# A change to a kernel

A Trainium2 kernel in raw Bass. Each change is traced through the code before it is run; then its result is given, and at the end why.

## The inputs

The reference program's inputs, by name, type and shape:

~~~text
x: float32 [12500, 64]
src: int32 [400000]
dst: int32 [400000]
edge_attr_32: float32 [400000, 32]
L0_gnn_u: float32 [16, 32]
L0_gnn_W1: float32 [192, 64]
L0_gnn_b1: float32 [64]
L0_gnn_W2: float32 [160, 64]
L0_gnn_b2: float32 [64]
L1_gnn_W1: float32 [64, 64]
L1_gnn_b1: float32 [64]
L1_gnn_We1: float32 [32, 64]
L1_gnn_be1: float32 [64]
L1_gnn_bias1: float32 [64]
L1_gnn_W2: float32 [64, 64]
L1_gnn_b2: float32 [64]
L1_gnn_We2: float32 [32, 64]
L1_gnn_be2: float32 [64]
L1_gnn_bias2: float32 [64]
L1_gnn_g1: float32 [64]
L1_gnn_beta1: float32 [64]
L1_gnn_g2: float32 [64]
L1_gnn_beta2: float32 [64]
~~~

## The kernel

This version passes the check below. Parts that the changes do not touch are left out, as marked.

~~~python
import concourse.bass as bass
from concourse import mybir
from contextlib import ExitStack
N, E, P, F, C, G = 12500, 400000, 128, 64, 32, 32
TILES = E // P
S = 5
STEPS = TILES // S
RING = 4
HEAD = 1 + RING
ITERS = (STEPS - HEAD) // RING
assert STEPS == HEAD + ITERS * RING
USES = [len(range(u, STEPS, RING)) for u in range(RING)]
NB = -(-N // P)
NPAD = NB * P
GB = 7
NG = NB // GB
# ... lines 17 to 33 stand in the diff
    ctx = ExitStack()
    with ctx:
        def sb(name, shape, dt=fp32):
            return ctx.enter_context(nc.sbuf_tensor(name, shape, dt))
        def ps(name, shape):
            return ctx.enter_context(nc.psum_tensor(name, shape, fp32))
        def sem(name):
            return ctx.enter_context(nc.semaphore(name))
        def dram(name, shape, dt=fp32):
# ... lines 43 to 58 stand in the diff
        wrap = sb("wrap", [P, P])
        ones = sb("ones", [P, P])
# ... lines 61 to 68 stand in the diff
        w_glob = [sb(f"w_glob{l}", [G + 1, F]) for l in range(2)]
# ... lines 70 to 76 left out
        first = sb("first", [P, NB + 1])
        last = sb("last", [P, NB])
        degree = sb("degree", [P, NB])
# ... lines 80 to 103 stand in the diff
        xflat = xn[:, :, :].rearrange("p b f -> p (b f)")
        tile_rows = xflat[:, 0:2 * GB * P].bitcast(i32).rearrange("p (h q e) -> p h q e", h=2, e=P)
        is_less = xflat[:, 2 * GB * P:3 * GB * P].rearrange("p (q e) -> p q e", e=P)
        xt = sb("xt", [F, 2, GB * P])
# ... lines 108 to 145 stand in the diff
        m14 = sb("m14", [P, 5, 2 * GB])
# ... lines 147 to 150 left out
        pre_ps = ps("pre_ps", [P, 2, 512])
        sum_ps = ps("sum_ps", [P, 4, 512])
        turn_ps = sum_ps[:, 2:4, :]
        out_ps = ps("out_ps", [P, 512])
        stat_ps = ps("stat_ps", [P, 512])
        turn = turn_ps.rearrange("p h n -> p (h n)")
        pre_wide = pre_ps[:, :, :].rearrange("p h n -> p (h n)")
# ... lines 158 to 160 left out
        xt_in = [sem(f"xt_in{h}") for h in range(2)]
# ... lines 162 to 174 stand in the diff
        act_step = sem("act_step")
# ... lines 176 to 181 left out
        first_known = sem("first_known")
# ... lines 183 to 222 stand in the diff
        cat_turned = [sem(f"cat_turned{l}") for l in range(3)]
# ... lines 224 to 249 left out
            def wait(self):
                self.engine.wait_ge(self.own, self.base + self.n)
            def link(self, ins):
                self.note(ins)
                self.wait()
        def loop(engine, times, body, count=None, per=None):
# ... lines 256 to 284 left out
            def loads(self, l, each=16):
                return (self.turn + l * USES[self.slot]) * each + each
            def pair_loads(self, l=0):
                return (self.turn + l * USES[self.pair]) * 16 + 16
        def pipeline(engine, body, lead=0, lag=0):
            for n in range(-lead, HEAD):
                body(Step(0, n))
            tail = -(-lead // RING) or 1
            with engine.Fori(1, ITERS + 1 - tail) as i:
                for j in range(1, RING + 1):
                    body(Step(i, j))
            for n in range(STEPS - tail * RING, STEPS + lag):
                body(Step(0, n))
        def wait(engine, on, value):
            if not isinstance(value, int) or value > 0:
                engine.wait_ge(on, value)
        def column(table, k):
            return table[:, bass.ds(k, 1)]
        def over(row, shape, axis):
            return row.unsqueeze(axis).to_broadcast(shape)
        block = ctx.enter_context(nc.Block())
        def wait_for_table(engine, l):
            if l == 0:
                engine.wait_ge(b_out[1], 16 * NG // 2)
            else:
                engine.wait_ge(table_out[l - 1], 16 * (NG, NG // 2)[l - 1])
# ... lines 311 to 320 stand in the diff
            sp.dma_start(tile_firsts[:, :], a["first_steps"].rearrange("(q c) -> q c", c=PER)).then_inc(firsts_in, 16)
            loads = [
# ... lines 323 to 354 left out
            sp.wait_ge(ab_kept, NG)
            store_b(sp, NG - 1)
            def load_index(m):
                sp.dma_start(index[:, m.slot:m.slot + m.both, :], a["src_steps"][bass.ds(m.number, m.both), :, :]
# ... lines 359 to 376 stand in the diff
            sp.wait_ge(pad_out, 16)
            for h in range(2):
                sp.wait_ge(b_out[h], 16 * NG // 2)
            for l in range(3):
                if l:
                    wait_for_table(sp, l)
                def steps(at, l=l):
                    m = at + 6
                    early = l == 0 and isinstance(m.number, int) and m.number < RING
                    if m.real and m.opens_pair and not early:
                        for u in range(2):
                            wait(sp, rows_in[l][m.slot + u], m.turn * (16 * S))
                        load_index(m)
                    m = at + 5
                    if l == 0 and m.real:
                        wait(sp, pre_done, m.number - RING + 1)
                        sp.reg_load(rank_regs, tile_ranks[:, bass.ds(m.number * S, S)])
                        for s in range(S):
# ... lines 395 to 400 stand in the diff
                        sp.dma_start(eat[:, m.slot:m.slot + m.both, :, :],
# ... lines 402 to 420 stand in the diff
                            if g >= 2:
# ... lines 422 to 424 left out
                        if g >= 2:
                            sp.wait_ge(x1_made, g - 1)
                            b0 = (g - 2) * GB
# ... lines 428 to 441 left out
            sp.dma_start(out[(NB - 1) * P:N, :], conv[0:REST, NB - 1, :]).then_inc(out_done, 16)
            sp.wait_ge(out_done, 16 * (NG // 2 + 1))
        @block.gpsimd
        def _(pool):
            for m in (tri, ident, before, shift, wrap, ones):
                nc.gpsimd.memset(m[:, :], 0.0 if m in (ident, shift, wrap) else 1.0).then_inc(pool_step, 1)
            nc.gpsimd.memset(unreal[:, :], -1.0).then_inc(pool_step, 1)
            exact = dict(allow_small_or_imprecise_dtypes=True)
# ... lines 450 to 460 stand in the diff
                                              (wrap, ALU.not_equal, 1.0, P - 1, 1, -1),
                                              (unreal, ALU.is_ge, 0.0, -REST, 1, 0)):
                nc.gpsimd.affine_select(out=m[:, :], in_=m[:, :], compare_op=op, fill=fill, base=base,
                                        pattern=[[st, P]], channel_multiplier=ch).then_inc(consts, 1)
            pool.wait_ge(tile_known, 1)
            dst_rows = a["dst_rows"]
            for g in range(NG):
                if g >= 2:
                    pool.wait_ge(rows_compared, g - 1)
                for q in range(GB):
                    b = g * GB + q
                    nc.gpsimd.indirect_dma_start(
                        tile_rows[:, g % 2, q, :], None, dst_rows[:, :],
                        bass.IndirectOffsetOnAxis(ap=tile_of[:, b:b + 1], axis=0)).then_inc(tile_rows_in[g % 2], 16)
            pool.wait_ge(place_known, 1)
            pool.wait_ge(ab_kept, NG)
            pool.wait_ge(term_low, NG)
            for b in range(NB):
# ... lines 479 to 489 stand in the diff
                def steps(at, l=l):
                    wait(pool, added if l == 0 else tile_summed[l],
                         (at.number - RING + 1) * (1 if l == 0 else S))
                    pool.wait_ge(index_in[at.pair], at.pair_loads(l))
                    pool.nop(nofuse=True)
                    for s in range(S):
                        to = message[:, at.slot, s, 0:F] if l == 1 else rows[:, at.slot, s, :]
                        nc.gpsimd.indirect_dma_start(
                            to, None, source_table[l][:, :],
# ... lines 499 to 514 stand in the diff
                        for q in range(GB):
                            nc.gpsimd.indirect_dma_start(
# ... lines 517 to 521 left out
        def _(pe):
# ... lines 523 to 545 left out
            pe.wait_ge(first_known, 1)
            mm(stat_ps[:, 0:NB], shift[:, :], first[:, 0:NB], start=True, stop=False)
            mm(stat_ps[:, 0:NB], wrap[:, :], first[:, 1:NB + 1], start=False, stop=True).then_inc(last_ps, 1)
# ... lines 549 to 628 stand in the diff
                        pe.wait_ge(cat_made[l], g + 1)
                        if not (peeled and h == 0):
                            pe.wait_ge(cat_t_made[l], g)
                        for q in range(GB):
                            one = nc.tensor.transpose(turn[0:CAT, q * P:(q + 1) * P], cat[:, h, q, :], ident[:, :])
                        one.then_inc(cat_turned[l], 1)
# ... lines 635 to 669 left out
        def _(act):
            copy = nc.scalar.copy
            for g in range(NG):
# ... lines 673 to 678 left out
                copy(terms_b[:, g * GB:(g + 1) * GB, 0:F], of[:, :, 0:F]).then_inc(term_high, 1)
                if g >= 2:
                    act.wait_ge(b_out[h], 16 * (g // 2))
                copy(b_rows[:, h, :, :], of[:, :, F:P]).then_inc(ab_kept, 1)
                act.wait_ge(term_rest, g + 1)
# ... lines 684 to 711 stand in the diff
                        act.wait_ge(cat_turned[l], g + 1)
                        if not peeled:
                            act.wait_ge(node_out[l], i * 2 + h - 1)
                        copy(cat_t[:, h, :], turn[0:CAT, 0:GB * P]).then_inc(cat_t_made[l], 1)
# ... lines 716 to 743 left out
        def _(dve):
# ... lines 745 to 747 left out
            def after_norm(src, centre, result, m, n, var_sem, dev_sem, done, g):
# ... lines 749 to 756 left out
                V.tensor_tensor(result, centre, over(m[:, 4, :], wide, 2), ALU.mult).then_inc(done, 1)
            def prefix():
# ... lines 759 to 761 left out
                link(V.tensor_tensor(t[3][:, :], t[3][:, :], stat_ps[:, 128:128 + NB], ALU.add))
            V.memset(w_edge[:, :], 0.0)
# ... lines 764 to 770 stand in the diff
            dve.wait_ge(consts, N_CONSTS)
            link(V.tensor_scalar(tf[0][:, :], tile_firsts[:, :], 7, None, ALU.arith_shift_right))
            link(V.tensor_scalar(tf[1][:, :], tile_firsts[:, :], P - 1, None, ALU.bitwise_and))
            V.tensor_tensor(oh_hi, over(along[0:ROWS, 0:NB], [ROWS, PER, NB], 1), over(tf[0][:, :], [ROWS, PER, NB], 2),
# ... lines 775 to 791 stand in the diff
            V.tensor_copy(glob_b[0:G, :], glob[:, 0:1].to_broadcast([G, P])).then_inc(globals_ready, 1)
# ... lines 793 to 803 stand in the diff
# ... lines 804 to 812 left out
                    link(V.tensor_tensor(is_less, tile_rows[:, h, :, :],
                                         over(node[:, bass.ds(g * GB, GB)], [P, GB, P], 2), ALU.is_lt))
# ... lines 815 to 896 stand in the diff
                    blocks = bass.ds(g * GB, GB)
                    dve.wait_ge(fetched_in[l][h], i * (16 * GB) + 16 * GB)
                    mask = some[:, blocks]
                    if l == 0:
                        V.tensor_tensor(cat[:, h, :, 0:F], fetched[:, h, :, 0:F], over(mask, [P, GB, F], 2),
                                        ALU.mult).then_inc(cat_made[l], 1)
# ... lines 903 to 964 left out
            def result(i, peeled):
                pair = bass.ds(i * 2 * GB, 2 * GB)
                yy, zz = (v[:, :, :, :].rearrange("p h q f -> p (h q) f") for v in (y, z))
                link(V.tensor_tensor(yy, conv[:, pair, :], over(gain[:, :], [P, 2 * GB, F], 1), ALU.mult))
                link(V.tensor_tensor(yy, yy, over(rows_b[:, 5, :], [P, 2 * GB, F], 1), ALU.add))
# ... lines 970 to 976 stand in the diff
    import concourse.bacc as bacc
    from concourse.bass_utils import run_bass_kernel_spmd as run
    x, src, dst, ea = (np.ascontiguousarray(inputs[n]) for n in ("x", "src", "dst", "edge_attr_32"))
# ... lines 980 to 988 left out
    arrays["edge_steps"] = np.ascontiguousarray(tiles.transpose(0, 2, 1, 3))
# ... lines 990 to 999 left out
~~~

## The check

Each version is built for the chip and then run in the instruction-level simulator with its race detector on. The run must end, and the outputs must be finite and agree with the reference within bounds. A version can fail by a data race, a semaphore race, a deadlock, NaN or inf, wrong values, a read of memory that it has not written, or a refusal by the build. The simulator fills memory that was never written with NaN and refuses most reads of bytes that still belong to an earlier tile.

## Change 1, to the kernel above

~~~diff
--- before.py
+++ after.py
@@ -17,17 +17,15 @@
 GW = GB * F
 REST = N - (NB - 1) * P
 PARTS = 3
-AT = PARTS * F // 2
-WIN = AT + 4
+WIN = PARTS * F // 2
 STACK = 3
-BESIDE = (([0], [], []), ([], [0, 1], [2]), ([], [2], [3, 4]), ([3], [], []), ([], [3, 4], [5, 6]))
+SPAN = NPAD + P
 W0 = F + C
 CAT = F + C + 2
 ROWS = 125
 PER = TILES // ROWS
 SCRATCH = 3 * PER * P
 EPS = 1e-5
-ROUND = 1.5 * (1 << 23)
 def build(nc, a, out):
     fp32, i32, bf16 = mybir.dt.float32, mybir.dt.int32, mybir.dt.bfloat16
     ALU, ACT, AX = mybir.AluOpType, mybir.ActivationFunctionType, mybir.AxisListType
@@ -43,16 +41,12 @@
             return nc.dram_tensor(name, shape, dt).ap()
         source_table = [dram(f"source_table{l}", (NPAD, F)) for l in range(3)]
         ranked = dram("ranked", (NPAD + P, WIN))
-        rank_table = dram("rank_table", (NPAD, 1), i32)
         first_rank = dram("first_rank", (ROWS, PER), i32)
-        goes_on_table = dram("goes_on_table", (TILES, P))
+        place_rows = dram("place_rows", (TILES, P), bf16)
         width = [F, W0, F]
-        sums = [dram(f"sums{l}", (STEPS * P * S, width[l])) for l in range(3)]
+        sums = [dram(f"sums{l}", (NPAD, width[l])) for l in range(3)]
         along = sb("along", [P, P])
         tri = sb("tri", [P, P])
-        upto = sb("upto", [P, P])
-        upto_b = sb("upto_b", [P, P], bf16)
-        along_b = sb("along_b", [P, P], bf16)
         ident = sb("ident", [P, P])
         before = sb("before", [P, P])
         shift = sb("shift", [P, P])
@@ -61,8 +55,6 @@
         unreal = sb("unreal", [P, P])
         node = sb("node", [P, NB])
         lane = sb("lane", [P, 1])
-        step_edge = sb("step_edge", [P, STEPS])
-        tile_edge = sb("tile_edge", [P, S, 2])
         eps = sb("eps", [P, 1])
         w_ab = sb("w_ab", [F, 2 * F])
         w_edge = sb("w_edge", [STACK * C, STACK * F])
@@ -80,24 +72,28 @@
         some = sb("some", [P, NB])
         rank = sb("rank", [P, NB])
         t = [sb(f"t{n}", [P, NB]) for n in range(6)]
-        ti = [sb(f"ti{n}", [P, NB], i32) for n in range(2)]
         tile_of = sb("tile_of", [P, NB], i32)
         place = sb("place", [P, NB], i32)
-        sum_row = sb("sum_row", [P, NB], i32)
         rank_i = sb("rank_i", [P, NB], i32)
         tile_firsts = sb("tile_firsts", [ROWS, PER], i32)
         tile_behind = sb("tile_behind", [ROWS, PER], i32)
-        tf = [sb(f"tf{n}", [ROWS, PER], i32) for n in range(4)]
+        tf = [sb(f"tf{n}", [ROWS, PER], i32) for n in range(2)]
+        moves = sb("moves", [ROWS, PER])
+        moves_upto = sb("moves_upto", [ROWS, PER])
+        row_moves = sb("row_moves", [ROWS, 1])
         tile_rank = sb("tile_rank", [ROWS, PER], i32)
         xn = sb("xn", [P, NB, F])
-        terms = sb("terms", [P, NB, WIN])
-        conv = terms[:, :, :].rearrange("p b w -> p (b w)")[:, 0:NB * F].rearrange("p (b f) -> p b f", f=F)
+        by_rank = sb("by_rank", [P, SPAN])
+        terms = by_rank[:, 0:NB * WIN].rearrange("p (b w) -> p b w", b=NB)
         edge_cat = sb("edge_cat", [P, NB, C + 2])
-        run_start = sb("run_start", [P, TILES])
+        edge_place = sb("edge_place", [P, TILES])
         scratch = sb("scratch", [P, SCRATCH])
         dst_i = scratch[0:ROWS, 0:PER * P].bitcast(i32)
-        edge_no = scratch[0:ROWS, PER * P:2 * PER * P]
-        starts = scratch[0:ROWS, 2 * PER * P:3 * PER * P]
+        places_b = scratch[0:ROWS, 0:PER * P // 2].bitcast(bf16)
+        starts = scratch[0:ROWS, PER * P:2 * PER * P]
+        starts_upto = scratch[0:ROWS, 2 * PER * P:3 * PER * P]
+        conv = scratch[:, 0:NB * F].rearrange("p (b f) -> p b f", f=F)
+        tile_ranks = scratch[0:1, NB * F:NB * F + TILES].bitcast(i32)
         onehots = xn[0:ROWS, :, :].rearrange("p b f -> p (b f)")
         oh_hi = onehots[:, 0:PER * NB].rearrange("p (c h) -> p c h", h=NB)
         oh_lo = onehots[:, PER * NB:PER * (NB + P)].rearrange("p (c l) -> p c l", l=P)
@@ -108,38 +104,28 @@
         b_rows = sb("b_rows", [P, 2, GB, F])
         index = sb("index", [P, RING, S], i32)
         rows = sb("rows", [P, RING, S, F])
-        goes_on = sb("goes_on", [1, RING, S * P])
         at = 0
         def part(n, parts=P):
             nonlocal at
             at += n
             return scratch[0:parts, at - n:at]
         eat = part(RING * 2 * P, STACK * C).rearrange("p (u n e) -> p u n e", u=RING, n=2)
-        ea = part(RING * S * C).rearrange("p (u s c) -> p u s c", u=RING, s=S)
         window = part(RING * S * WIN).rearrange("p (u s w) -> p u s w", u=RING, s=S)
+        place_row = part(RING * S * P // 2).bitcast(bf16).rearrange("p (u n) -> p u n", u=RING)
         spread = part(S * P).bitcast(bf16).rearrange("p (u s e) -> p u s e", u=2, s=S)
-        begun = part(S * P // 2).bitcast(bf16).rearrange("p (s e) -> p s e", s=S)
-        unended = part(S * P // 2).bitcast(bf16).rearrange("p (s e) -> p s e", s=S)
-        reach_b = part(S * P).bitcast(bf16).rearrange("p (u s e) -> p u s e", u=2, s=S)
-        plain = part(2 * S * F).rearrange("p (u s f) -> p u s f", u=2, s=S)
-        bounds = part(S * 2).rearrange("p (s w) -> p s w", s=S)
-        tile_ranks = part(TILES, 1).bitcast(i32)
-        assert at <= SCRATCH
-        reach = sb("reach", [P, 2, S, P])
+        assert at <= NB * F and NB * F + TILES <= SCRATCH
+        hit = sb("hit", [P, 2, S, P])
         summed_in = sb("summed_in", [P, 2, S, F])
         message = sb("message", [P, RING, S, W0])
-        kept = sb("kept", [P, RING, S, W0])
         node_idx = sb("node_idx", [P, 2, GB], i32)
         fetched = sb("fetched", [P, 2, GB, W0])
         cat = sb("cat", [P, 2, GB, CAT])
-        message_b = message[:, :, :, :].rearrange("p u s w -> p (u s w)").bitcast(bf16)\
-            .rearrange("p (u s w) -> p u s w", u=RING, s=S)
         window_b = window.rearrange("p u s w -> p (u s w)").bitcast(bf16)\
             .rearrange("p (u s w) -> p u s w", u=RING, s=S)
-        terms_b = terms[:, :, :].rearrange("p b w -> p (b w)").bitcast(bf16).rearrange("p (b w) -> p b w", b=NB)
+        terms_b = by_rank[:, 0:NB * WIN].bitcast(bf16).rearrange("p (b w) -> p b w", b=NB)
         def within(of, at, n, parts=P):
             return of[:, :, :, :].rearrange("p u s w -> p (u s w)")[0:parts, at:at + n]
-        cat_t = within(kept, 0, 2 * GB * P, CAT).rearrange("p (h n) -> p h n", h=2)
+        cat_t = sb("cat_t", [CAT, 2, GB * P])
         y = within(message, 0, 2 * GW).rearrange("p (h q f) -> p h q f", h=2, q=GB)
         z = within(message, 2 * GW, 2 * GW).rearrange("p (h q f) -> p h q f", h=2, q=GB)
         m7 = sb("m7", [P, 5, GB])
@@ -162,13 +148,11 @@
         xn_in = sem("xn_in")
         tile_rows_in = [sem(f"tile_rows_in{h}") for h in range(2)]
         b_out = [sem(f"b_out{h}") for h in range(2)]
-        rank_out = sem("rank_out")
         pad_out = sem("pad_out")
         ranked_out = sem("ranked_out")
-        tile_rank_in = sem("tile_rank_in")
         first_rank_out = sem("first_rank_out")
         ranks_in = sem("ranks_in")
-        goes_on_out = sem("goes_on_out")
+        places_out = sem("places_out")
         consts = sem("consts")
         pool_step = sem("pool_step")
         dve_step = sem("dve_step")
@@ -183,40 +167,40 @@
         last_ps = sem("last_ps")
         some_known = sem("some_known")
         rank_ps = sem("rank_ps")
-        rank_known = sem("rank_known")
         place_known = sem("place_known")
         globals_ready = sem("globals_ready")
         ab_done = sem("ab_done")
         ab_kept = sem("ab_kept")
-        starts_turned = sem("starts_turned")
-        run_kept = sem("run_kept")
-        goes_on_made = sem("goes_on_made")
+        moves_known = sem("moves_known")
+        row_moves_ps = sem("row_moves_ps")
+        tile_rank_known = sem("tile_rank_known")
+        places_known = sem("places_known")
+        places_b_made = sem("places_b_made")
+        places_turned = sem("places_turned")
+        places_kept = sem("places_kept")
         cleared = sem("cleared")
-        sum_row_known = sem("sum_row_known")
         slot = range(RING)
         index_in = {u: sem(f"index_in_{u}") for u in (0, 2)}
         rows_in = [[sem(f"rows_in{l}_{u}") for u in slot] for l in range(3)]
-        goes_on_in = {u: sem(f"goes_on_in_{u}") for u in (0, 2)}
         eat_in = {u: sem(f"eat_in_{u}") for u in (0, 2)}
         ea_in = [sem(f"ea_in_{u}") for u in slot]
         window_in = [sem(f"window_in_{u}") for u in slot]
+        place_row_in = [sem(f"place_row_in_{u}") for u in slot]
         spread_made = sem("spread_made")
-        reach_made = [sem(f"reach_made{l}") for l in range(3)]
+        hit_made = [sem(f"hit_made{l}") for l in range(3)]
+        by_rank_cleared = sem("by_rank_cleared")
         pre_done = sem("pre_done")
         added = sem("added")
-        message_made = [sem(f"message_made{l}") for l in range(2)]
-        bounds_made = sem("bounds_made")
-        high_made = sem("high_made")
-        rest_made = sem("rest_made")
-        mid_made = sem("mid_made")
+        message_made = sem("message_made")
         term_high = sem("term_high")
         term_rest = sem("term_rest")
         term_mid = sem("term_mid")
         term_low = sem("term_low")
-        begun_made = sem("begun_made")
         tile_summed = [sem(f"tile_summed{l}") for l in range(3)]
-        tile_kept = [sem(f"tile_kept{l}") for l in range(3)]
-        sums_out = [sem(f"sums_out_{u}") for u in slot]
+        tile_added = [sem(f"tile_added{l}") for l in range(3)]
+        rank_turned = [sem(f"rank_turned{l}") for l in range(3)]
+        rank_kept = [sem(f"rank_kept{l}") for l in range(3)]
+        sums_out = [[sem(f"sums_out{l}_{h}") for h in range(2)] for l in range(3)]
         idx_copied = [sem(f"idx_copied{l}") for l in range(3)]
         fetched_in = [[sem(f"fetched_in{l}_{h}") for h in range(2)] for l in range(3)]
         cat_made = [sem(f"cat_made{l}") for l in range(3)]
@@ -311,10 +295,9 @@
         def store_b(sp, g):
             sp.dma_start(source_table[0][g * GB * P:(g + 1) * GB * P, :].rearrange("(b p) f -> p b f", p=P),
                          b_rows[:, g % 2, :, :]).then_inc(b_out[g % 2], 16)
-        def store_sums(engine, l, m):
-            engine.wait_ge(tile_kept[l], (m.number + 1) * S)
-            to = sums[l][bass.ds(m.number * (P * S), P * S), :].rearrange("(p s) w -> p s w", s=S)
-            engine.dma_start(to, kept[:, m.slot, :, 0:width[l]]).then_inc(sums_out[m.slot], 16)
+        def turned(g):
+            to = (turn, pre_wide)[g % 2]
+            return to[:, 0:GB * P].rearrange("p (q w) -> p q w", w=P)
         @block.sync
         def _(sp):
             rank_regs = [ctx.enter_context(sp.register(f"rank{s}")) for s in range(S)]
@@ -359,18 +342,16 @@
                              .rearrange("k p s -> p k s")).then_inc(index_in[m.slot], 16)
             for n in range(0, RING, 2):
                 load_index(Step(0, n))
-            sp.wait_ge(goes_on_made, 1)
-            sp.dma_start(goes_on_table.rearrange("(q c) e -> q (c e)", c=PER), starts).then_inc(goes_on_out, 16)
-            sp.wait_ge(rank_known, 1)
-            sp.dma_start(rank_table.rearrange("(p b) o -> p (b o)", p=P), rank_i[:, :]).then_inc(rank_out, 16)
+            sp.wait_ge(places_b_made, 1)
+            sp.dma_start(place_rows.rearrange("(q c) e -> q (c e)", c=PER), places_b).then_inc(places_out, 16)
             sp.dma_start(ranked[NPAD:NPAD + P, :], cat[:, 0, 0:2, :].rearrange("p q w -> p (q w)")[:, 0:WIN]).then_inc(pad_out, 16)
             sp.wait_ge(first_known, 1)
             sp.dma_start(xn[:, :, :], a["x"].rearrange("(b p) f -> p b f", p=P)).then_inc(xn_in, 16)
-            sp.wait_ge(tile_rank_in, 16 * PER)
+            sp.wait_ge(tile_rank_known, 1)
             sp.dma_start(first_rank, tile_rank[:, :]).then_inc(first_rank_out, 16)
             sp.wait_ge(first_rank_out, 16)
-            sp.wait_ge(run_kept, PER)
-            sp.wait_ge(goes_on_out, 16)
+            sp.wait_ge(places_kept, PER)
+            sp.wait_ge(places_out, 16)
             sp.dma_start(tile_ranks, first_rank.rearrange("q c -> (q c)").unsqueeze(0)).then_inc(ranks_in, 16)
             sp.wait_ge(ranks_in, 16)
             sp.wait_ge(ranked_out, 16 * NB)
@@ -395,6 +376,10 @@
                             r = sp.snap(rank_regs[s], min_val=0, max_val=NPAD)
                             sp.dma_start(window[:, m.slot, s, :], ranked[bass.ds(r, P), :])\
                                 .then_inc(window_in[m.slot], 16)
+                        wait(sp, spread_made, m.number - RING + 1)
+                        sp.dma_start(place_row[:, m.slot, :], place_rows[bass.ds(m.number * S, S), :]
+                                     .rearrange("s e -> (s e)").partition_broadcast(P))\
+                            .then_inc(place_row_in[m.slot], 16)
                     m = at + 4
                     if l == 0 and m.real and m.opens_pair:
                         wait(sp, pre_done, m.number - RING + 2)
@@ -402,19 +387,14 @@
                                      a["edge_t_steps"][bass.ds(m.number, m.both), :, :, :]
                                      .rearrange("k c n e -> c k n e")).then_inc(eat_in[m.slot], 16)
                     if l == 1 and m.real:
-                        wait(sp, message_made[l], m.number - RING + 1)
-                        sp.dma_start(ea[:, m.slot, :, :], a["edge_steps"][bass.ds(m.number, 1), :, :, :]
+                        wait(sp, tile_summed[l], (m.number - RING + 1) * S)
+                        sp.dma_start(message[:, m.slot, :, F:W0], a["edge_steps"][bass.ds(m.number, 1), :, :, :]
                                      .rearrange("k p s c -> (k p) s c")).then_inc(ea_in[m.slot], 16)
-                    m = at + 2
-                    if m.real and m.opens_pair:
-                        wait(sp, tile_summed[l], (m.number - RING + 2) * S)
-                        sp.dma_start(goes_on[:, m.slot:m.slot + m.both, :]
-                                     .rearrange("o k n -> o (k n)"), goes_on_table[bass.ds(m.number * S, m.both * S), :]
-                                     .rearrange("s e -> (s e)").unsqueeze(0)).then_inc(goes_on_in[m.slot], 16)
-                    m = at + -1
-                    if m.real and l:
-                        store_sums(sp, l, m)
-                pipeline(sp, steps, lead=6, lag=1)
+                pipeline(sp, steps, lead=6)
+                for g in range(NG):
+                    sp.wait_ge(rank_kept[l], g + 1)
+                    sp.dma_start(sums[l][g * GB * P:(g + 1) * GB * P, :].rearrange("(b p) w -> p b w", p=P),
+                                 fetched[:, g % 2, :, 0:width[l]]).then_inc(sums_out[l][g % 2], 16)
                 if l == 0:
                     for g in range(NG + 2):
                         if g < NG:
@@ -450,11 +430,6 @@
             nc.gpsimd.iota(along[:, :], pattern=[[1, P]], base=0, channel_multiplier=0, **exact).then_inc(consts, 1)
             nc.gpsimd.iota(node[:, :], pattern=[[P, NB]], base=0, channel_multiplier=1, **exact).then_inc(consts, 1)
             nc.gpsimd.iota(lane[:, :], pattern=[[1, 1]], base=0, channel_multiplier=1, **exact).then_inc(consts, 1)
-            nc.gpsimd.iota(step_edge[:, :], pattern=[[S * P, STEPS]], base=0, channel_multiplier=0, **exact)\
-                .then_inc(consts, 1)
-            nc.gpsimd.iota(tile_edge[:, :, :], pattern=[[P, S], [0, 2]], base=-(TILES - 1) * P, channel_multiplier=0,
-                           **exact).then_inc(consts, 1)
-            nc.gpsimd.iota(edge_no, pattern=[[1, PER * P]], base=0, channel_multiplier=0, **exact).then_inc(consts, 1)
             pool.wait_ge(pool_step, 7)
             for m, op, fill, base, ch, st in ((tri, ALU.is_ge, 0.0, 0, 1, -1), (ident, ALU.not_equal, 1.0, 0, 1, -1),
                                               (before, ALU.is_ge, 0.0, -1, -1, 1), (shift, ALU.not_equal, 1.0, -1, 1, -1),
@@ -479,11 +454,6 @@
                 nc.gpsimd.indirect_dma_start(
                     ranked[:, :], bass.IndirectOffsetOnAxis(ap=place[:, b:b + 1], axis=0),
                     terms[:, b, :], None).then_inc(ranked_out, 16)
-            pool.wait_ge(rank_out, 16)
-            for c in range(PER):
-                nc.gpsimd.indirect_dma_start(
-                    tile_rank[:, c:c + 1], None, rank_table[:, :],
-                    bass.IndirectOffsetOnAxis(ap=tf[3][:, c:c + 1], axis=0)).then_inc(tile_rank_in, 16)
             for h in range(2):
                 pool.wait_ge(b_out[h], 16 * NG // 2)
             for l in range(3):
@@ -499,16 +469,14 @@
                             bass.IndirectOffsetOnAxis(ap=index[:, at.slot, s:s + 1], axis=0))\
                             .then_inc(rows_in[l][at.slot], 16)
                 pipeline(pool, steps)
-                if l == 0:
-                    pool.wait_ge(sum_row_known, 1)
-                for u in slot:
-                    pool.wait_ge(sums_out[u], 16 * USES[u] * (l + 1))
+                for h in range(2):
+                    pool.wait_ge(sums_out[l][h], 16 * NG // 2)
                 def groups(i, peeled, l=l):
                     for h in range(2):
                         g = i * 2 + h
                         if not peeled:
                             pool.wait_ge(cat_made[l], i * 2 + h - 1)
-                        nc.gpsimd.tensor_copy(node_idx[:, h, :], sum_row[:, bass.ds(g * GB, GB)])\
+                        nc.gpsimd.tensor_copy(node_idx[:, h, :], rank_i[:, bass.ds(g * GB, GB)])\
                             .then_inc(idx_copied[l], 1)
                         pool.wait_ge(idx_copied[l], g + 1)
                         pool.nop(nofuse=True)
@@ -549,80 +517,60 @@
             pe.wait_ge(some_known, 1)
             mm(stat_ps[:, 128:128 + NB], before[:, :], some[:, :], start=True, stop=True)
             mm(stat_ps[:, 256:256 + NB], ones[:, :], some[:, :], start=True, stop=True).then_inc(rank_ps, 1)
-            pe.wait_ge(goes_on_made, 1)
+            pe.wait_ge(moves_known, 1)
+            mm(stat_ps[0:ROWS, 384:385], tri[0:ROWS, 0:ROWS], moves_upto[:, PER - 1:PER], start=True, stop=True)\
+                .then_inc(row_moves_ps, 1)
+            pe.wait_ge(places_known, 1)
             for c in range(PER):
                 if c >= 2:
-                    pe.wait_ge(run_kept, c - 1)
+                    pe.wait_ge(places_kept, c - 1)
                 elif c == 0:
                     pe.wait_ge(ab_kept, NG)
-                nc.tensor.transpose(turn_ps[:, c % 2, 0:ROWS], edge_no[:, c * P:(c + 1) * P], ident[0:ROWS, 0:ROWS])\
-                    .then_inc(starts_turned, 1)
-            def nothing_behind(at, s):
-                return isinstance(at.number, int) and at.number == 0 and s == 0
-            def own_ready(at, l):
-                if l < 2:
-                    pe.wait_ge(message_made[l], at.number + 1)
-                if l:
-                    pe.wait_ge(rows_in[l][at.slot], at.loads(0, 16 * S))
-                pe.wait_ge(reach_made[l], at.number + 1)
-            def own(at, s, l):
-                w = width[l]
-                to = sum_ps[:, (at.j * S + s) % 4, 0:w]
-                first_tile = nothing_behind(at, s)
-                if l == 0:
-                    for c in range(PARTS):
-                        one = mm(to, reach_b[:, at.half, s, :], message_b[:, at.slot, s, c * F:(c + 1) * F],
-                                 start=(c == 0), stop=(first_tile and c == PARTS - 1))
-                else:
-                    one = mm(to, reach[:, at.half, s, :], (message if l == 1 else rows)[:, at.slot, s, 0:w],
-                             start=True, stop=first_tile)
-                if first_tile:
-                    one.then_inc(tile_summed[l], 1)
+                nc.tensor.transpose(turn_ps[:, c % 2, 0:ROWS], starts[:, c * P:(c + 1) * P], ident[0:ROWS, 0:ROWS])\
+                    .then_inc(places_turned, 1)
+            def before_relu(m):
+                pe.wait_ge(eat_in[m.pair], m.pair_loads())
+                wait(pe, added, m.number - 1)
+                pe.wait_ge(spread_made, m.number + 1)
+                pe.wait_ge(window_in[m.slot], m.loads(0, 16 * S))
+                for q in range(0, S, STACK):
+                    n = min(STACK, S - q)
+                    mm(pre_ps[:, m.half, q * F:(q + n) * F], eat[0:n * C, m.slot, q // STACK, :],
+                       w_edge[0:n * C, 0:n * F], start=True, stop=False)
+                    for s in range(q, q + n):
+                        for c in range(PARTS):
+                            one = mm(pre_ps[:, m.half, s * F:(s + 1) * F], spread[:, m.half, s, :],
+                                     window_b[:, m.slot, s, c * F:(c + 1) * F], start=False,
+                                     stop=(c == PARTS - 1 and s == q + n - 1))
+                one.then_inc(pre_done, 1)
             for l in range(3):
                 w = width[l]
                 def steps(at, l=l, w=w):
-                    ahead = at + 2
-                    has_pre = l == 0 and ahead.real
-                    if has_pre:
-                        pe.wait_ge(eat_in[ahead.pair], ahead.pair_loads())
-                        wait(pe, added, ahead.number - 1)
-                    if at.real:
-                        pe.wait_ge(goes_on_in[at.pair], at.pair_loads(l))
-                        if l:
-                            own_ready(at, l)
+                    if l == 0 and (at + 2).real:
+                        before_relu(at + 2)
+                    if not at.real:
+                        return
+                    if l == 0:
+                        pe.wait_ge(message_made, at.number + 1)
+                    else:
+                        pe.wait_ge(rows_in[l][at.slot], at.loads(0, 16 * S))
+                        if l == 1:
+                            pe.wait_ge(ea_in[at.slot], at.loads(0))
+                    pe.wait_ge(hit_made[l], at.number + 1)
                     for s in range(S):
-                        if at.real:
-                            if l:
-                                own(at, s, l)
-                            if not nothing_behind(at, s):
-                                pe.wait_ge(tile_kept[l], at.number * S + s)
-                                behind = kept[0:1, at.slot, s - 1, 0:w] if s else kept[0:1, (at + -1).slot, S - 1, 0:w]
-                                mm(sum_ps[:, (at.j * S + s) % 4, 0:w], goes_on[:, at.slot, s * P:(s + 1) * P], behind,
-                                   start=False, stop=True).then_inc(tile_summed[l], 1)
-                        if l == 0:
-                            edges_of, terms_of, own_of = BESIDE[s]
-                            if has_pre:
-                                for q in edges_of:
-                                    n = min(STACK, S - q)
-                                    mm(pre_ps[:, ahead.half, q * F:(q + n) * F], eat[0:n * C, ahead.slot, q // STACK, :],
-                                       w_edge[0:n * C, 0:n * F], start=True, stop=False)
-                                if s == 1:
-                                    pe.wait_ge(spread_made, ahead.number + 1)
-                                for q in terms_of:
-                                    for c in range(PARTS):
-                                        ahead_one = mm(pre_ps[:, ahead.half, q * F:(q + 1) * F],
-                                                       spread[:, ahead.half, q, :],
-                                                       window_b[:, ahead.slot, q, c * F:(c + 1) * F], start=False,
-                                                       stop=(c == PARTS - 1 and q in (STACK - 1, S - 1)))
-                            for q in own_of:
-                                of = at + q // S
-                                if of.real:
-                                    if q == S:
-                                        own_ready(of, l)
-                                    own(of, q % S, l)
-                    if has_pre:
-                        ahead_one.then_inc(pre_done, 1)
+                        wait(pe, tile_added[l], at.number * S + (s - 3))
+                        mm(sum_ps[0:w, (at.j * S + s) % 4, 0:P], (message if l < 2 else rows)[:, at.slot, s, 0:w],
+                           hit[:, at.half, s, :], start=True, stop=True).then_inc(tile_summed[l], 1)
                 pipeline(pe, steps, lead=2 if l == 0 else 0)
+                pe.wait_ge(tile_added[l], TILES)
+                for g in range(NG):
+                    if g >= 2:
+                        pe.wait_ge(rank_kept[l], g - 1)
+                    for q in range(GB):
+                        b0 = (g * GB + q) * P
+                        one = nc.tensor.transpose(turned(g)[:, q, 0:w], by_rank[0:w, b0:b0 + P], ident[0:w, 0:w])
+                    one.then_inc(rank_turned[l], 1)
+                pe.wait_ge(rank_kept[l], NG)
                 def groups(i, peeled, l=l):
                     for h in range(2):
                         g = i * 2 + h
@@ -684,28 +632,18 @@
                 copy(terms_b[:, g * GB:(g + 1) * GB, F:2 * F], y[:, h, :, :]).then_inc(term_mid, 1)
             for l in range(3):
                 w = width[l]
-                def steps(at, l=l, w=w):
-                    m = at + 1
-                    if at.real:
-                        wait(act, sums_out[at.slot], at.loads(l) - 16)
-                    for s in range(S):
-                        if at.real:
-                            act.wait_ge(tile_summed[l], at.number * S + s + 1)
-                            copy(kept[:, at.slot, s, 0:w], sum_ps[:, (at.j * S + s) % 4, 0:w])\
-                                .then_inc(tile_kept[l], 1)
-                        if l == 0 and s == 0 and m.real:
-                            act.wait_ge(added, m.number + 1)
-                            wait(act, message_made[0], m.number - 1)
-                            nc.scalar.activation(plain[:, m.half, :, :], summed_in[:, m.half, :, :], ACT.Relu)
-                        if l == 0 and s == 1 and m.real:
-                            nc.scalar.activation(message_b[:, m.slot, :, 0:F], summed_in[:, m.half, :, :], ACT.Relu)\
-                                .then_inc(high_made, 1)
-                        if l == 0 and s == 3 and m.real:
-                            act.wait_ge(rest_made, m.number + 1)
-                            copy(message_b[:, m.slot, :, F:2 * F], plain[:, m.half, :, :]).then_inc(mid_made, 1)
-                        if l == 0 and s == 2 and (at + -1).real:
-                            store_sums(act, l, at + -1)
-                pipeline(act, steps, lead=1 if l == 0 else 0, lag=1 if l == 0 else 0)
+                def steps(at):
+                    act.wait_ge(added, at.number + 1)
+                    wait(act, tile_summed[0], (at.number - RING + 1) * S)
+                    nc.scalar.activation(message[:, at.slot, :, 0:F], summed_in[:, at.half, :, :], ACT.Relu)\
+                        .then_inc(message_made, 1)
+                if l == 0:
+                    pipeline(act, steps)
+                for g in range(NG):
+                    act.wait_ge(rank_turned[l], g + 1)
+                    if g >= 2:
+                        act.wait_ge(sums_out[l][g % 2], 16 * (g // 2))
+                    copy(fetched[:, g % 2, :, 0:w], turned(g)[:, :, 0:w]).then_inc(rank_kept[l], 1)
                 def groups(i, peeled, l=l):
                     for h in range(2):
                         g = i * 2 + h
@@ -764,7 +702,6 @@
             V.memset(cat[:, :, :, :], 0.0).then_inc(cleared, 1)
             V.memset(eps[:, :], EPS)
             V.memset(first[:, NB:NB + 1], float(E))
-            V.memset(terms[:, :, AT + 2:WIN], 0.0)
             V.memset(edge_cat[:, :, C + 1:C + 2], 1.0)
             V.memset(glob_b[G:G + 1, :], 1.0)
             dve.wait_ge(firsts_in, 16)
@@ -775,17 +712,12 @@
                             ALU.is_equal)
             V.tensor_tensor(oh_lo, over(along[0:ROWS, :], [ROWS, PER, P], 1), over(tf[1][:, :], [ROWS, PER, P], 2),
                             ALU.is_equal).then_inc(hot, 1)
-            link(V.scalar_tensor_tensor(tf[3][:, :], tf[1][:, :], float(NB), tf[0][:, :], ALU.mult, ALU.add))
             dve.wait_ge(counted, 1)
             V.tensor_copy(t[0][:, :], stat_ps[:, 0:NB]).then_inc(counts_kept, 1)
             dve.wait_ge(prefixed, 1)
             prefix()
             link(V.tensor_scalar(t[4][:, :], t[3][:, :], -1.0, 0.0, ALU.add, ALU.max))
             V.tensor_copy(tile_of[:, :], t[4][:, :]).then_inc(tile_known, 1)
-            V.tensor_copy(along_b[:, :], along[:, :])
-            link(V.scalar_tensor_tensor(upto[:, :], along[:, :], 1.0, tri[:, :], ALU.add, ALU.mult))
-            link(V.tensor_scalar(upto[:, :], upto[:, :], -1.0, None, ALU.add))
-            V.tensor_copy(upto_b[:, :], upto[:, :])
             dve.wait_ge(weights_in, 16 * N_WEIGHTS)
             for l in range(2):
                 V.tensor_tensor(w_cat[l][W0:W0 + 1, :], w_cat[l][W0:W0 + 1, :], w_be[W0:W0 + 1, l, :], ALU.add)
@@ -793,11 +725,17 @@
             dve.wait_ge(dst_in, 32)
             d3 = dst_i.rearrange("q (c e) -> q c e", e=P)
             s3 = starts.rearrange("q (c e) -> q c e", e=P)
-            V.memset(s3[:, :, 0:1], 1.0)
+            u3 = starts_upto.rearrange("q (c e) -> q c e", e=P)
+            V.tensor_tensor(moves[:, :], tile_behind[:, :], d3[:, :, P - 1], ALU.not_equal)
+            V.memset(s3[:, :, 0:1], 0.0)
             link(V.tensor_tensor(s3[:, :, 1:P], d3[:, :, 1:P], d3[:, :, 0:P - 1], ALU.not_equal))
-            link(V.tensor_tensor(starts, starts, edge_no, ALU.mult))
-            link(V.tensor_tensor_scan(edge_no, starts, starts, 0.0, ALU.max, ALU.max))
-            V.tensor_tensor(s3, d3, over(tile_behind[:, :], [ROWS, PER, P], 2), ALU.is_equal).then_inc(goes_on_made, 1)
+            link(V.tensor_tensor_scan(starts_upto, starts, starts, 0.0, ALU.add, ALU.max))
+            V.tensor_tensor(s3, u3, over(u3[:, :, 0], [ROWS, PER, P], 2), ALU.subtract).then_inc(places_known, 1)
+            dve.wait_ge(places_known, 1)
+            V.tensor_copy(places_b, starts).then_inc(places_b_made, 1)
+            link(V.tensor_tensor(moves[:, :], moves[:, :], s3[:, :, P - 1], ALU.add))
+            V.tensor_tensor_scan(moves_upto[:, :], moves[:, :], moves[:, :], 0.0, ALU.add, ALU.max)\
+                .then_inc(moves_known, 1)
             def compare(i, peeled):
                 for h in range(2):
                     g = i * 2 + h
@@ -815,82 +753,69 @@
                     V.tensor_reduce(t[5][:, bass.ds(g * GB, GB)], is_less, AX.X, ALU.add).then_inc(rows_compared, 1)
             loop(dve, NG // 2, compare, count)
             dve.wait_ge(rows_compared, NG)
-            link(V.scalar_tensor_tensor(first[:, 0:NB], t[4][:, :], float(P), t[5][:, :], ALU.mult, ALU.add))
-            V.tensor_copy(terms[:, :, AT:AT + 1], first[:, 0:NB].unsqueeze(2)).then_inc(first_known, 1)
+            V.scalar_tensor_tensor(first[:, 0:NB], t[4][:, :], float(P), t[5][:, :], ALU.mult, ALU.add)\
+                .then_inc(first_known, 1)
             dve.wait_ge(last_ps, 1)
             link(V.tensor_copy(last[:, :], stat_ps[:, 0:NB]))
             link(V.tensor_tensor(degree[:, :], last[:, :], first[:, 0:NB], ALU.subtract))
             V.tensor_scalar(some[:, :], degree[:, :], 1.0, None, ALU.min).then_inc(some_known, 1)
-            V.tensor_copy(terms[:, :, AT + 1:AT + 2], last[:, :].unsqueeze(2))
             V.tensor_copy(edge_cat[:, :, C:C + 1], degree[:, :].unsqueeze(2))
             dve.wait_ge(rank_ps, 1)
             prefix()
-            V.tensor_copy(rank_i[:, :], t[3][:, :]).then_inc(rank_known, 1)
+            V.tensor_copy(rank_i[:, :], t[3][:, :])
             link(V.scalar_tensor_tensor(t[4][:, :], node[:, :], t[2][:, NB - 1:NB], t[3][:, :], ALU.add, ALU.subtract))
             link(V.tensor_tensor(t[5][:, :], t[3][:, :], t[4][:, :], ALU.subtract))
             link(V.tensor_tensor(t[5][:, :], t[5][:, :], some[:, :], ALU.mult))
             V.tensor_tensor(place[:, :], t[5][:, :], t[4][:, :], ALU.add).then_inc(place_known, 1)
-            by_tile = run_start[:, :].rearrange("p (q c) -> p c q", c=PER)
+            dve.wait_ge(row_moves_ps, 1)
+            link(V.tensor_copy(row_moves[:, :], stat_ps[0:ROWS, 384:385]))
+            V.tensor_scalar(tile_rank[:, :], moves_upto[:, :], -1.0, row_moves[:, 0:1], ALU.mult, ALU.add)\
+                .then_inc(tile_rank_known, 1)
+            by_tile = edge_place[:, :].rearrange("p (q c) -> p c q", c=PER)
             for c in range(PER):
-                dve.wait_ge(starts_turned, c + 1)
-                V.tensor_scalar(by_tile[:, c, :], turn_ps[:, c % 2, 0:ROWS], -float(c * P), None, ALU.add)\
-                    .then_inc(run_kept, 1)
-            link(V.tensor_scalar(ti[0][:, :], first[:, 0:NB], float(E - 1), None, ALU.min))
-            link(V.tensor_scalar(ti[1][:, :], ti[0][:, :], P - 1, None, ALU.bitwise_and))
-            link(V.tensor_tensor(t[0][:, :], ti[0][:, :], ti[1][:, :], ALU.subtract))
-            link(V.tensor_scalar(t[1][:, :], t[0][:, :], -1.0 / P, float(TILES - 1), ALU.mult, ALU.add))
-            link(V.tensor_scalar(t[2][:, :], t[1][:, :], -float(S // 2), 1.0 / S, ALU.add, ALU.mult))
-            link(V.tensor_scalar(t[2][:, :], t[2][:, :], ROUND, None, ALU.add))
-            link(V.tensor_scalar(t[2][:, :], t[2][:, :], -ROUND, None, ALU.add))
-            link(V.scalar_tensor_tensor(t[3][:, :], t[2][:, :], float(P * S - S), t[1][:, :], ALU.mult, ALU.add))
-            V.scalar_tensor_tensor(sum_row[:, :], ti[1][:, :], float(S), t[3][:, :], ALU.mult, ALU.add)\
-                .then_inc(sum_row_known, 1)
+                dve.wait_ge(places_turned, c + 1)
+                V.tensor_copy(by_tile[:, c, :], turn_ps[:, c % 2, 0:ROWS]).then_inc(places_kept, 1)
+            add_regs = [ctx.enter_context(dve.register(f"add_rank{s}")) for s in range(S)]
             for l in range(3):
-                def steps(at, l=l):
-                    m = at + 1
+                w = width[l]
+                if l == 0:
+                    dve.wait_ge(ranked_out, 16 * NB)
+                    dve.wait_ge(places_kept, PER)
+                    dve.wait_ge(ranks_in, 16)
+                V.memset(by_rank[:, :], 0.0).then_inc(by_rank_cleared, 1)
+                def steps(at, l=l, w=w):
+                    o, m = at + 3, at + 1
+                    if at.real:
+                        dve.reg_load(add_regs, tile_ranks[:, bass.ds(at.number * S, S)])
+                    if l == 0 and o.real:
+                        dve.wait_ge(place_row_in[o.slot], o.loads(0))
+                        wait(dve, pre_done, o.number - 1)
+                        V.tensor_scalar(spread[:, o.half, :, :].rearrange("p s e -> p (s e)"), place_row[:, o.slot, :],
+                                        lane[:, 0:1], None, ALU.is_equal).then_inc(spread_made, 1)
                     if l == 0 and m.real:
                         dve.wait_ge(pre_done, m.number + 1)
                         dve.wait_ge(rows_in[0][m.slot], m.loads(0, 16 * S))
-                        wait(dve, high_made, m.number - 1)
+                        wait(dve, message_made, m.number - 1)
                         V.tensor_tensor(summed_in[:, m.half, :, :].rearrange("p s f -> p (s f)"),
                                         pre_ps[:, m.half, 0:S * F],
                                         rows[:, m.slot, :, :].rearrange("p s f -> p (s f)"), ALU.add)\
                             .then_inc(added, 1)
                     if m.real:
                         wait(dve, tile_summed[l], (m.number - 1) * S)
-                        to, of = (reach_b, upto_b) if l == 0 else (reach, upto)
+                        V.tensor_tensor(hit[:, m.half, :, :], over(along[:, :], [P, S, P], 1),
+                                        over(edge_place[:, bass.ds(m.number * S, S)], [P, S, P], 2), ALU.is_equal)\
+                            .then_inc(hit_made[l], 1)
+                    if at.real:
                         for s in range(S):
-                            one = V.tensor_scalar(to[:, m.half, s, :], of[:, :], column(run_start, m.number * S + s),
-                                                  None, ALU.is_ge)
-                        one.then_inc(reach_made[l], 1)
-                    if l == 1 and m.real:
-                        dve.wait_ge(ea_in[m.slot], m.loads(0))
-                        wait(dve, tile_summed[l], (m.number - RING + 1) * S)
-                        V.tensor_scalar(message[:, m.slot, :, F:W0], ea[:, m.slot, :, :], 1.0, None, ALU.mult)\
-                            .then_inc(message_made[l], 1)
-                    n = at + 3
-                    if l == 0 and n.real:
-                        wait(dve, spread_made, n.number)
-                        dve.wait_ge(window_in[n.slot], n.loads(0, 16 * S))
-                        V.scalar_tensor_tensor(bounds, window[:, n.slot, :, AT:AT + 2], column(step_edge, n.number),
-                                               tile_edge[:, :, :], ALU.add, ALU.add).then_inc(bounds_made, 1)
-                        dve.wait_ge(bounds_made, n.number + 1)
-                        for s in range(S):
-                            V.tensor_scalar(begun[:, s, :], along_b[:, :], bounds[:, s, 0:1], None, ALU.is_ge)
-                            one = V.tensor_scalar(unended[:, s, :], along_b[:, :], bounds[:, s, 1:2], None, ALU.is_lt)
-                        one.then_inc(begun_made, 1)
-                    if l == 0 and m.real:
-                        dve.wait_ge(high_made, m.number + 1)
-                        V.tensor_tensor(plain[:, m.half, :, :], plain[:, m.half, :, :], message_b[:, m.slot, :, 0:F],
-                                        ALU.subtract).then_inc(rest_made, 1)
-                    if l == 0 and n.real:
-                        dve.wait_ge(begun_made, n.number + 1)
-                        wait(dve, pre_done, n.number - 1)
-                        V.tensor_tensor(spread[:, n.half, :, :], begun, unended, ALU.mult).then_inc(spread_made, 1)
-                    if l == 0 and m.real:
-                        dve.wait_ge(mid_made, m.number + 1)
-                        V.tensor_tensor(message_b[:, m.slot, :, 2 * F:3 * F], plain[:, m.half, :, :],
-                                        message_b[:, m.slot, :, F:2 * F], ALU.subtract).then_inc(message_made[0], 1)
+                            r = dve.snap(add_regs[s], min_val=0, max_val=NPAD)
+                            at_rank = by_rank[0:w, bass.ds(r, P)]
+                            dve.wait_ge(tile_summed[l], at.number * S + s + 1)
+                            if isinstance(at.number, int) and at.number == 0 and s == 0:
+                                dve.wait_ge(by_rank_cleared, l + 1)
+                            else:
+                                dve.wait_ge(tile_added[l], at.number * S + s)
+                            V.tensor_tensor(at_rank, at_rank, sum_ps[0:w, (at.j * S + s) % 4, 0:P], ALU.add)\
+                                .then_inc(tile_added[l], 1)
                 pipeline(dve, steps, lead=3 if l == 0 else 1)
                 def inputs_of(i, h, l):
                     g = i * 2 + h
@@ -970,7 +895,7 @@
                 link(V.tensor_tensor(yy, yy, xn[:, pair, :], ALU.add))
                 after_norm(yy, zz, conv[:, pair, :], m14, 2 * GB, last_var_made, last_dev_made, final_made, i)
             loop(dve, NG // 2, result, count)
-N_CONSTS = 12
+N_CONSTS = 9
 N_WEIGHTS = 28
 def kernel(**inputs):
     import numpy as np
~~~

### Trace

1. The hunks, in order.
- Constants: `WIN` = 96, `SPAN` = 12544 + 128 = 12672; `PER` = 25, `NB` = 98, `SCRATCH` = 9600.
- DRAM: `place_rows` (bf16) is new; `sums` is indexed by rank.
- SBUF: `by_rank` holds `terms`; `moves`, `moves_upto`, `row_moves`, `edge_place`, `hit`, `cat_t` are new; `places_b`, `starts`, `starts_upto`, `conv`, `tile_ranks`, `place_row` are views of `scratch`.
- Semaphores: `moves_known`, `row_moves_ps`, `places_*`, `tile_added`, `rank_turned`, `rank_kept`, per-layer `sums_out`.
- SP: stores `places_b`, loads `place_row`, loads edges into `message[..., F:W0]`, stores `fetched` to `sums`.
- Pool: three iotas and the `tile_rank` gathers go; `rank_i` is the gather index.
- PE: a new matmul into `stat_ps[0:ROWS, 384:385]`; `before_relu`; one matmul per tile into `sum_ps`; transposes of `by_rank`.
- ACT: one Relu per step; copies `turned(g)` to `fetched`.
- DVE: places and moves, `tile_rank`, `spread`, `hit`, adds into `by_rank`.
- `N_CONSTS` = 9.

2. Constants. Pool raises `consts` for three iotas (`along`, `node`, `lane`) and six selects (`tri`, `ident`, `before`, `shift`, `wrap`, `unreal`). That is 9, equal to `N_CONSTS`.

3. Space. Added per partition: `by_rank` 50688 against `terms` 39200 (+11488), `cat_t` 7168, the move tables about 200. Removed: `kept` 7680, `goes_on` 10240, `step_edge` 2500, `upto` and its two bf16 companions 1024, `ti` and `sum_row` 1176. SBUF use shrinks. The parts take 1024 + 1920 + 1280 + 640 = 4864 ≤ 6272, and 6272 + 3125 = 9397 ≤ 9600, so the assert holds.

4. Views of `scratch`. `places_b` covers words 0 to 1599, inside `dst_i`. Is `dst_i` still being read when it is overwritten? Its readers are the `moves` compare and the linked `s3` compare; a link and `dve.wait_ge(places_known, 1)` stand before the copy. `tile_ranks` (6272 to 9396) overlaps the end of `starts` (3200 to 6399) and `starts_upto`. SP loads it only after `sp.wait_ge(places_kept, PER)` and `sp.wait_ge(places_out, 16)`, which follow the transposes of `starts` and its store. The `window`, `place_row` and `eat` loads come later still on SP, behind `ranks_in`.

5. The new matmul. `stat_ps = ps("stat_ps", [P, 512])` is 512 fp32 per partition, one 2 KiB bank. PE runs:
`mm(stat_ps[:, 256:256 + NB], ones, some, ...).then_inc(rank_ps, 1)`
`pe.wait_ge(moves_known, 1)`
`mm(stat_ps[0:ROWS, 384:385], tri[0:ROWS, 0:ROWS], moves_upto[:, PER - 1:PER], ...).then_inc(row_moves_ps, 1)`
DVE raises `moves_known` at the scan just before `def compare`. It raises `some_known` only after the compare loop, `first_known` and `last_ps`. PE has passed `pe.wait_ge(some_known, 1)` before it reaches these lines, so the wait on `moves_known` is already met and holds nothing back.

6. What DVE does at that moment. It runs `dve.wait_ge(rank_ps, 1)` and then `prefix()`, whose printed line is `link(V.tensor_tensor(t[3][:, :], t[3][:, :], stat_ps[:, 128:128 + NB], ALU.add))`. This reads columns 128 to 225 of the `stat_ps` bank on all 128 partitions. The other lines of `prefix` are left out. Does anything order this read against the write to column 384?
- Write before read: DVE's only wait on it is `dve.wait_ge(row_moves_ps, 1)`, placed after `prefix()` and after `place_known`. `rank_ps` rises on the earlier matmul and says nothing of the later one.
- Read before write: PE waits on no DVE semaphore between `rank_ps` and the new matmul other than `moves_known`, raised before `prefix()` is even issued.

Partitions 0 to 124 span all four quadrants, the same ones DVE reads. The Trainium skill, "PSUM — Partial Sum Buffer", states that a TensorE write and a VectorE read on one bank and quadrant collide even at disjoint columns, and that PSUM must be guarded by bank, not by address. Both accesses are released by the same event, the increment of `rank_ps`. Earlier uses of the bank are guarded: the `last` copy is linked before `some_known`, which PE awaits before writing columns 128 and 256. In the old version PE went from `rank_ps` to transposes into `turn_ps`, other banks. This is an unordered pair on one bank in every schedule.

7. `tile_rank`. `tri` keeps 1 where partition ≥ column, so column 384 holds the row totals from row m onward; subtracting `moves_upto` leaves the moves of later tiles. `row_moves` is linked before its use as pointer scalar, and SP waits on `tile_rank_known`. Its bank read comes after `row_moves_ps`, and no printed PE line writes `stat_ps` afterwards.

8. `before_relu`. The group at q = 0 sets `start=True` on columns 0 to 191 and finishes tiles 0 to 2. The group at q = 3 then clears the bank's written bits, writes 192 to 319 and accumulates only there, so the first group's finished data stays. Reuse of a half: step 2 waits `added` ≥ 1, DVE's read for step 0.

9. `sum_ps` ring. Tile t uses bank t % 4 and waits `tile_added` ≥ t − 3: t = 4 needs 1 (tile 0 added), t = 3124 needs 3121 (tile 3120 added). DVE waits `tile_summed` ≥ t + 1 and `tile_added` ≥ t, which chains the overlapping `by_rank` updates. The largest offset 12544 + 128 equals `SPAN`.

10. Step rings. `place_row` for step 4 waits `spread_made` ≥ 1; `spread` for step 2 waits `pre_done` ≥ 1; `hit` for step 2 waits `tile_summed` ≥ 5; the Relu of step 4 waits `tile_summed[0]` ≥ 5. A cycle? DVE at step n makes `spread` n + 3 after `pre_done` n + 2, which PE issues at its step n before needing `message_made` and `hit_made` n + 1, both raised through DVE's step n − 1. Every wait has an earlier producer.

11. `by_rank` and `fetched`. The first memset waits `ranked_out` = 16 · 98, the end of the scatter that reads `terms`; the first add waits `by_rank_cleared`. PE transposes after `tile_added` = 3125, alternates `turn` and `pre_wide` with `rank_kept` ≥ g − 1, and ends on `rank_kept` = 14. ACT at g = 13 waits `sums_out[l][1]` ≥ 96, six stores of that half. Pool gathers after 112 on both halves, when all 12544 rows of `sums` are written. `rank_i` lost its own semaphore, but linked instructions and `place_known` follow it, and Pool waits on `place_known`. The group code that uses `pre_wide` is left out.

12. Weighing. Steps 2 to 4 and 7 to 11 close on printed lines. Steps 5 and 6 leave a TensorE write to column 384 of `stat_ps` unordered against the VectorE read of the same bank in `prefix()`. It lies in the setup, before any pipeline step, and the missing order does not depend on timing. The forecast is a data race in the form of a PSUM bank conflict.

Verdict before the run: it fails with a data race (chance of passing: 14 in 100).

### Result

The version failed with a data race.

~~~text
PsumBankConflict: PSUM bank conflict (core 0): DVE READ(stat_ps) and the earlier PE WRITE(stat_ps) both use PSUM bank 7, partitions 0-31, and nothing orders them: the earlier instruction is PE instruction #326 and engine DVE is only synchronized with PE instructions through #325.
Prior Instruction I-3443 :  PE Matmult wait:S[moves_known]>=1 out=[dt.float32@stat_ps_set+384:[[512, 125], [1, 1]]] in=[dt.float32@moves_upto_set+24:[[25, 125], [1, 1]], dt.float32@tri_set:[[128, 125], [1, 125]]] start_tensor_calc=True stop_tensor_calc=True tile_size=(128, 128) tile_position=(0, 0)  update:S[row_moves_ps]++1
Current Instruction I-5854 : DVE TensorCopy wait:S[rank_ps]>=1 out=[dt.float32@t1_set:[[98, 128], [1, 98]]] in=[dt.float32@stat_ps_set+256:[[512, 128], [1, 98]]]  update:S[dve_step]++1
~~~

## Trying a fix

Steps 5 and 6 found it: the DVE TensorCopy at `stat_ps` column 256, released by `rank_ps`, meets PE instruction #326 writing column 384 in bank 7. The repair must place that matmul before the `rank_ps` increment, after `some_known` has closed earlier reads.

~~~diff
--- before.py
+++ after.py
@@ -516,9 +516,9 @@
             mm(stat_ps[:, 0:NB], wrap[:, :], first[:, 1:NB + 1], start=False, stop=True).then_inc(last_ps, 1)
             pe.wait_ge(some_known, 1)
-            mm(stat_ps[:, 128:128 + NB], before[:, :], some[:, :], start=True, stop=True)
-            mm(stat_ps[:, 256:256 + NB], ones[:, :], some[:, :], start=True, stop=True).then_inc(rank_ps, 1)
             pe.wait_ge(moves_known, 1)
             mm(stat_ps[0:ROWS, 384:385], tri[0:ROWS, 0:ROWS], moves_upto[:, PER - 1:PER], start=True, stop=True)\
                 .then_inc(row_moves_ps, 1)
+            mm(stat_ps[:, 128:128 + NB], before[:, :], some[:, :], start=True, stop=True)
+            mm(stat_ps[:, 256:256 + NB], ones[:, :], some[:, :], start=True, stop=True).then_inc(rank_ps, 1)
             pe.wait_ge(places_known, 1)
             for c in range(PER):
~~~

With the order changed, `rank_ps` rises on the last of the three matmuls, so `prefix()` starts with no printed PE write to `stat_ps` pending. The later starts clear written bits, not the finished data in column 384. `moves_known` precedes `some_known` on DVE, so no cycle arises, and no count or space changes. The risk is a second fault in the large pipeline rewrite that the early stop hid. Chance of passing: 77 in 100.

The patched version passed the check.

The run confirms that PE's queue order and `rank_ps` now cover the column 384 write, and it shows no second fault; the patched version was not run on a chip. This is a cure without an added wait; given up is only the new matmul's overlap with `prefix()`. "The repair must place that matmul before the `rank_ps` increment" is false: `pe.wait_ge(place_known, 1)` before the matmul in its old place would also order the pair.

## Why change 1 failed

The deciding rule comes from the Trainium skill, "PSUM — Partial Sum Buffer": a TensorE write and a VectorE read on one bank and quadrant collide even at disjoint columns. In the earlier kernel `prefix()` was safe because the next printed PE writes went to `turn_ps`, in other banks. On a chip (not run) an overlap raises `PSUM_COLLISION`, status 1004, and the read may return wrong data.

The trace in hindsight. Steps 5 and 6 decided it. Step 6 quoted the read of columns 128 to 225; the message names the copy from column 256, likely in the left-out lines of `prefix`, under the same missing order. Step 6: "Both accesses are released by the same event, the increment of `rank_ps`" is false. Only DVE's read waits on `rank_ps`; the new matmul waits on `moves_known`, already met, and merely follows in PE's queue.

Step 4: "its store" is false, since `starts` itself is not stored; `places_out` counts the store of `places_b`. Step 10: "which PE issues at its step n" is false; PE step k runs `before_relu(k + 2)` and brings `pre_done` to k + 3, so n + 2 comes at step n − 1.

Step 9's bank t % 4 rested on the unprinted definition of `at.j`, and the reuse of halves and slots in steps 8 and 10 rested on those of `half` and `slot`. Step 11 itself names group code that is left out. So step 12's claim that steps 7 to 11 "close on printed lines" is false for steps 8 to 11. The patched version keeps that code and the unprinted `pre_wide` use of step 11; the check accepted both.

To carry over. When a change puts a new matmul into free columns of an existing PSUM tensor, list every VectorE or ScalarE access to that bank and quadrant, and check that a semaphore orders each against the new write. A wait on the matmul issued just before does not cover the one after it.
